# First full version of the DLRM forward kernel: hand-synchronised gather, pairwise-interaction and streamed-weight MLP pipeline on five engines

A Trainium2 kernel in raw Bass, reviewed for correctness before it was run.

## The reference

~~~python
import numpy as np
import jax
import jax.numpy as jnp
def _softmax(x, axis=-1):
    return jax.nn.softmax(x, axis=axis)
def _gelu(x):
    return jax.nn.gelu(x, approximate=True)
def _silu(x):
    return jax.nn.silu(x)
def _sigmoid(x):
    return jax.nn.sigmoid(x)
def _layernorm(x, axis=-1, eps=1e-05):
    m = jnp.mean(x, axis=axis, keepdims=True)
    v = jnp.var(x, axis=axis, keepdims=True)
    return (x - m) / jnp.sqrt(v + eps)
def _scatter_add(tgt, idx, src, axis=0):
    return tgt.at[idx].add(src)
def _segment_sum(src, seg, n):
    return jax.ops.segment_sum(src, seg, n)
kernel_name = 'mk_rec_standalone_d1_rec_r8_401c7f'
def setup_inputs(seed: int=0):
    np.random.seed(seed)
    _w = jnp.asarray
    def _rec_inputs():
        import jax
        import jax.numpy as jnp
        _rk = jax.random.key(seed)
        r_numerical_input = -0.00338568 + 1.0005 * jax.random.normal(jax.random.fold_in(_rk, 1), (2048, 13), jnp.float32)
        r_categorical_inputs = jnp.stack([jax.random.randint(jax.random.fold_in(jax.random.fold_in(_rk, 2), 0), (2048,), 2, 12500, jnp.int32), jax.random.randint(jax.random.fold_in(jax.random.fold_in(_rk, 2), 1), (2048,), 1, 99999, jnp.int32), jax.random.randint(jax.random.fold_in(jax.random.fold_in(_rk, 2), 2), (2048,), 0, 12500, jnp.int32), jax.random.randint(jax.random.fold_in(jax.random.fold_in(_rk, 2), 3), (2048,), 5, 12500, jnp.int32), jax.random.randint(jax.random.fold_in(jax.random.fold_in(_rk, 2), 4), (2048,), 20, 99993, jnp.int32), jax.random.randint(jax.random.fold_in(jax.random.fold_in(_rk, 2), 5), (2048,), 0, 99993, jnp.int32), jax.random.randint(jax.random.fold_in(jax.random.fold_in(_rk, 2), 6), (2048,), 2, 99999, jnp.int32), jax.random.randint(jax.random.fold_in(jax.random.fold_in(_rk, 2), 7), (2048,), 2, 99995, jnp.int32), jax.random.randint(jax.random.fold_in(jax.random.fold_in(_rk, 2), 8), (2048,), 0, 99999, jnp.int32), jax.random.randint(jax.random.fold_in(jax.random.fold_in(_rk, 2), 9), (2048,), 2, 99986, jnp.int32), jax.random.randint(jax.random.fold_in(jax.random.fold_in(_rk, 2), 10), (2048,), 4, 99999, jnp.int32), jax.random.randint(jax.random.fold_in(jax.random.fold_in(_rk, 2), 11), (2048,), 15, 99999, jnp.int32), jax.random.randint(jax.random.fold_in(jax.random.fold_in(_rk, 2), 12), (2048,), 0, 99989, jnp.int32), jax.random.randint(jax.random.fold_in(jax.random.fold_in(_rk, 2), 13), (2048,), 5, 99990, jnp.int32), jax.random.randint(jax.random.fold_in(jax.random.fold_in(_rk, 2), 14), (2048,), 2, 99996, jnp.int32), jax.random.randint(jax.random.fold_in(jax.random.fold_in(_rk, 2), 15), (2048,), 3, 99994, jnp.int32), jax.random.randint(jax.random.fold_in(jax.random.fold_in(_rk, 2), 16), (2048,), 0, 99998, jnp.int32), jax.random.randint(jax.random.fold_in(jax.random.fold_in(_rk, 2), 17), (2048,), 13, 99998, jnp.int32), jax.random.randint(jax.random.fold_in(jax.random.fold_in(_rk, 2), 18), (2048,), 10, 12498, jnp.int32), jax.random.randint(jax.random.fold_in(jax.random.fold_in(_rk, 2), 19), (2048,), 0, 99999, jnp.int32), jax.random.randint(jax.random.fold_in(jax.random.fold_in(_rk, 2), 20), (2048,), 0, 99995, jnp.int32), jax.random.randint(jax.random.fold_in(jax.random.fold_in(_rk, 2), 21), (2048,), 1, 99998, jnp.int32), jax.random.randint(jax.random.fold_in(jax.random.fold_in(_rk, 2), 22), (2048,), 1, 99997, jnp.int32), jax.random.randint(jax.random.fold_in(jax.random.fold_in(_rk, 2), 23), (2048,), 2, 99989, jnp.int32), jax.random.randint(jax.random.fold_in(jax.random.fold_in(_rk, 2), 24), (2048,), 6, 12500, jnp.int32), jax.random.randint(jax.random.fold_in(jax.random.fold_in(_rk, 2), 25), (2048,), 2, 99995, jnp.int32)], axis=1)
        return (r_numerical_input, r_categorical_inputs)
    r_numerical_input, r_categorical_inputs = _rec_inputs()
    def _L0_rec_setup():
        import jax, jax.numpy as jnp
        import numpy as np
        B = 2048
        NUM_DENSE = 13
        NUM_TABLES = 26
        VOCAB = 12500
        D = 128
        BOT = [512, 256, 128]
        TOP = [1024, 1024, 512, 256, 1]
        TOP_IN = 27 * 26 // 2 + D + 1
        def _linear_params(key, fan_in, fan_out):
            kw, kb = jax.random.split(key)
            w = jax.random.normal(kw, (fan_out, fan_in), jnp.float32) * np.sqrt(2.0 / (fan_in + fan_out))
            b = jax.random.normal(kb, (fan_out,), jnp.float32) * np.sqrt(1.0 / fan_out)
            return (w, b)
        def _dlrm_forward(numerical_input, categorical_inputs, emb_tables, bot_params, top_params):
            x = numerical_input
            for w, b in bot_params:
                x = jax.nn.relu(x @ w.T + b)
            bottom = x
            emb = jax.vmap(lambda tbl, idx: tbl[idx])(emb_tables, categorical_inputs.T)
            concat = jnp.concatenate([bottom[:, None, :], jnp.transpose(emb, (1, 0, 2))], axis=1)
            inter = jnp.einsum('bnd,bmd->bnm', concat, concat)
            ti, tj = jnp.tril_indices(NUM_TABLES + 1, -1)
            inter_flat = inter[:, ti, tj]
            pad = jnp.zeros((numerical_input.shape[0], 1), dtype=bottom.dtype)
            y = jnp.concatenate([bottom, inter_flat, pad], axis=1)
            for w, b in top_params[:-1]:
                y = jax.nn.relu(y @ w.T + b)
            w, b = top_params[-1]
            return y @ w.T + b
        key = jax.random.key(seed)
        ks = jax.random.split(key, 16)
        numerical_input = jax.random.normal(ks[0], (B, NUM_DENSE), jnp.float32)
        categorical_inputs = jax.random.randint(ks[1], (B, NUM_TABLES), 0, VOCAB, jnp.int64 if jax.config.jax_enable_x64 else jnp.int32)
        bound = np.sqrt(1.0 / VOCAB)
        emb_tables = jax.random.uniform(ks[2], (NUM_TABLES, VOCAB, D), jnp.float32, -bound, bound)
        bw0, bb0 = _linear_params(ks[3], NUM_DENSE, BOT[0])
        bw1, bb1 = _linear_params(ks[4], BOT[0], BOT[1])
        bw2, bb2 = _linear_params(ks[5], BOT[1], BOT[2])
        tw0, tb0 = _linear_params(ks[6], TOP_IN, TOP[0])
        tw0 = tw0.at[:, -1].set(0.0)
        tw1, tb1 = _linear_params(ks[7], TOP[0], TOP[1])
        tw2, tb2 = _linear_params(ks[8], TOP[1], TOP[2])
        tw3, tb3 = _linear_params(ks[9], TOP[2], TOP[3])
        tw4, tb4 = _linear_params(ks[10], TOP[3], TOP[4])
        return dict(numerical_input=numerical_input, categorical_inputs=categorical_inputs, emb_tables=emb_tables, bw0=bw0, bb0=bb0, bw1=bw1, bb1=bb1, bw2=bw2, bb2=bb2, tw0=tw0, tb0=tb0, tw1=tw1, tb1=tb1, tw2=tw2, tb2=tb2, tw3=tw3, tb3=tb3, tw4=tw4, tb4=tb4)
    _L0_rec_all = _L0_rec_setup()
    _L0_rec_in = {k: v for k, v in _L0_rec_all.items() if k in ('emb_tables', 'bw0', 'bb0', 'bw1', 'bb1', 'bw2', 'bb2', 'tw0', 'tb0', 'tw1', 'tb1', 'tw2', 'tb2', 'tw3', 'tb3', 'tw4', 'tb4')}
    del _L0_rec_all
    return {'r_numerical_input': r_numerical_input, 'r_categorical_inputs': r_categorical_inputs, 'L0_rec_emb_tables': _L0_rec_in['emb_tables'], 'L0_rec_bw0': _L0_rec_in['bw0'], 'L0_rec_bb0': _L0_rec_in['bb0'], 'L0_rec_bw1': _L0_rec_in['bw1'], 'L0_rec_bb1': _L0_rec_in['bb1'], 'L0_rec_bw2': _L0_rec_in['bw2'], 'L0_rec_bb2': _L0_rec_in['bb2'], 'L0_rec_tw0': _L0_rec_in['tw0'], 'L0_rec_tb0': _L0_rec_in['tb0'], 'L0_rec_tw1': _L0_rec_in['tw1'], 'L0_rec_tb1': _L0_rec_in['tb1'], 'L0_rec_tw2': _L0_rec_in['tw2'], 'L0_rec_tb2': _L0_rec_in['tb2'], 'L0_rec_tw3': _L0_rec_in['tw3'], 'L0_rec_tb3': _L0_rec_in['tb3'], 'L0_rec_tw4': _L0_rec_in['tw4'], 'L0_rec_tb4': _L0_rec_in['tb4']}
def reference(r_numerical_input, r_categorical_inputs, L0_rec_emb_tables, L0_rec_bw0, L0_rec_bb0, L0_rec_bw1, L0_rec_bb1, L0_rec_bw2, L0_rec_bb2, L0_rec_tw0, L0_rec_tb0, L0_rec_tw1, L0_rec_tb1, L0_rec_tw2, L0_rec_tb2, L0_rec_tw3, L0_rec_tb3, L0_rec_tw4, L0_rec_tb4):
    import jax
    import jax.numpy as jnp
    def _L0_rec_ref(numerical_input, categorical_inputs, emb_tables, bw0, bb0, bw1, bb1, bw2, bb2, tw0, tb0, tw1, tb1, tw2, tb2, tw3, tb3, tw4, tb4):
        import jax, jax.numpy as jnp
        import numpy as np
        B = 2048
        NUM_DENSE = 13
        NUM_TABLES = 26
        VOCAB = 12500
        D = 128
        BOT = [512, 256, 128]
        TOP = [1024, 1024, 512, 256, 1]
        TOP_IN = 27 * 26 // 2 + D + 1
        def _linear_params(key, fan_in, fan_out):
            kw, kb = jax.random.split(key)
            w = jax.random.normal(kw, (fan_out, fan_in), jnp.float32) * np.sqrt(2.0 / (fan_in + fan_out))
            b = jax.random.normal(kb, (fan_out,), jnp.float32) * np.sqrt(1.0 / fan_out)
            return (w, b)
        def _dlrm_forward(numerical_input, categorical_inputs, emb_tables, bot_params, top_params):
            x = numerical_input
            for w, b in bot_params:
                x = jax.nn.relu(x @ w.T + b)
            bottom = x
            emb = jax.vmap(lambda tbl, idx: tbl[idx])(emb_tables, categorical_inputs.T)
            concat = jnp.concatenate([bottom[:, None, :], jnp.transpose(emb, (1, 0, 2))], axis=1)
            inter = jnp.einsum('bnd,bmd->bnm', concat, concat)
            ti, tj = jnp.tril_indices(NUM_TABLES + 1, -1)
            inter_flat = inter[:, ti, tj]
            pad = jnp.zeros((numerical_input.shape[0], 1), dtype=bottom.dtype)
            y = jnp.concatenate([bottom, inter_flat, pad], axis=1)
            for w, b in top_params[:-1]:
                y = jax.nn.relu(y @ w.T + b)
            w, b = top_params[-1]
            return y @ w.T + b
        bot = [(bw0, bb0), (bw1, bb1), (bw2, bb2)]
        top = [(tw0, tb0), (tw1, tb1), (tw2, tb2), (tw3, tb3), (tw4, tb4)]
        return _dlrm_forward(numerical_input, categorical_inputs, emb_tables, bot, top)
    y = _L0_rec_ref(r_numerical_input, r_categorical_inputs, L0_rec_emb_tables, L0_rec_bw0, L0_rec_bb0, L0_rec_bw1, L0_rec_bb1, L0_rec_bw2, L0_rec_bb2, L0_rec_tw0, L0_rec_tb0, L0_rec_tw1, L0_rec_tb1, L0_rec_tw2, L0_rec_tb2, L0_rec_tw3, L0_rec_tb3, L0_rec_tw4, L0_rec_tb4)
    return y
_drawn_inputs = setup_inputs
def setup_inputs(seed=0):
    import zlib
    import numpy as np
    out = dict(_drawn_inputs(seed))
    spreads = {}
    factors = {}
    for name, (base, spread) in spreads.items():
        noise = np.random.default_rng([zlib.crc32(name.encode()), seed]).standard_normal(out[name].shape)
        drawn = base * np.exp(spread * noise) if base else spread * noise
        out[name] = jnp.asarray(drawn.astype(out[name].dtype))
    for name, factor in factors.items():
        out[name] = (out[name] * factor).astype(out[name].dtype)
    return out
~~~

## The kernel

A first version; none has passed the check yet.

The kernel computes the whole DLRM forward pass in four batch tiles of 512. The next tile's embedding gathers and pairwise dot products overlap the current tile's top MLP. Dense layers keep near-fp32 accuracy by splitting each operand into a float32r high part and remainder and summing three products. Weights for two large layers stream through a two-slot ring, and Scalar, Vector and TensorE walk the same step list under counting semaphores.

~~~python
from contextlib import ExitStack
import concourse.bass as bass
from concourse import mybir
ALU = mybir.AluOpType
ACT = mybir.ActivationFunctionType
F32 = mybir.dt.float32
F32R = mybir.dt.float32r
I32 = mybir.dt.int32
P = 128
BATCH = 2048
TILE = 512
TILES = BATCH // TILE
UNITS = TILE // P
TABLES = 26
VOCAB = 12500
D = 128
ITEMS = TABLES + 1
ITEM_PITCH = 32
PAIRS = ITEMS * (ITEMS - 1) // 2
TOP_IN = D + PAIRS + 1
DENSE = 13
S = 4
GRAM_M = (S - 1) * ITEM_PITCH + ITEMS
COLS = ITEMS - 1
CHUNK = 4
CHUNKS = -(-TABLES // CHUNK)
WIDTH = [min(CHUNK, TABLES - CHUNK * k) for k in range(CHUNKS)]
GRAMS = 4
FWDS = -(-COLS // CHUNK)
PAIR_TILES = 3
PAIR_ROWS = [P, P, PAIRS + 1 - 2 * P]
TP_FWD = UNITS * CHUNKS
TP_BACK = TP_FWD + FWDS
TP_USES = TP_BACK + PAIR_TILES
GP_USES = UNITS * GRAMS
BOT_SIZES = [512, 256, 128]
BOT_BLOCKS = 7
NB = TILES * BOT_BLOCKS
BOT_SPLIT = 6
L0, L1, L2, L3, L4 = 0, 8, 16, 20, 22
BLOCKS = 24
SPLIT_BLOCKS = 22
STREAM = 12
RAW_HEAD = 10
RAWC = 1024
TP_ENGINE = ["D" if c % 3 == 2 else "A" for c in range(TP_FWD)] + ["D"] * FWDS + ["B"] * PAIR_TILES
def used(engine, r):
    return sum(e in (engine, "B") for e in TP_ENGINE[:r + 1])
TPA, TPD = used("A", TP_USES), used("D", TP_USES)
def pair_at(n):
    return sum(ITEMS - 1 - i for i in range(n))
def front_steps():
    steps = []
    for u in range(UNITS):
        for k in range(CHUNKS):
            steps.append(("chunk", CHUNKS * u + k))
            if u and k in (1, 2, 4, 5):
                steps.append(("gram", GRAMS * (u - 1) + [1, 2, 4, 5].index(k)))
    return steps + [("gram", GRAMS * (UNITS - 1) + h) for h in range(GRAMS)]
def head_schedule():
    def bottoms(a):
        return [("bottom", t, b) for b in range(BOT_BLOCKS) for t in (a, a + 1)]
    steps = [("raw", r) for r in range(4)] + bottoms(0) + [("raw", 4)]
    front = front_steps()
    late = bottoms(2)
    for i, b in enumerate(late):
        if i % 2 == 0:
            steps.append(front.pop(0))
        steps.append(b)
        if i in (2, 4, 6, 8, 10):
            steps.append(("raw", 5 + (i - 2) // 2))
    steps += [("split", 0), ("split", 1)] + front
    steps += [("fwd", f) for f in range(FWDS)] + [("back", k) for k in range(PAIR_TILES)]
    return steps + [("x0",)]
def body_schedule(with_front):
    cost = [1] * 8 + [2] * 12
    front = front_steps() if with_front else []
    lead, spread = 3, 19.0
    steps, total = [], sum(cost[:19])
    done, put, whole = 0, 0, len(front)
    def feed(upto):
        nonlocal put
        while put < upto and front:
            steps.append(front.pop(0))
            put += 1
    feed(lead)
    for b in range(20):
        if b == 18:
            feed(whole)
        steps.append(("block", b))
        if L1 <= b < L3 and (with_front or b - L1 < STREAM - 2):
            steps.append(("split", b - L1 + 2))
        done += cost[b]
        feed(lead + int((whole - lead) * done / (total - 2)))
        if with_front and b == 18:
            steps += [("fwd", f) for f in range(4)]
    if with_front:
        steps += [("fwd", f) for f in range(4, FWDS)]
    steps += [("block", 20), ("block", 21)]
    if with_front:
        steps += [("back", k) for k in range(PAIR_TILES)] + [("x0",)]
    return steps + [("block", 22), ("block", 23)]
def dlrm(nc, idx, xt, bw0, bw1, bw2, bias, w4, b4, wt0, wt3, wstream, tables, y):
    head, body, tail = head_schedule(), body_schedule(True), body_schedule(False)
    with ExitStack() as ctx:
        def sb(name, shape, dt):
            return ctx.enter_context(nc.sbuf_tensor(name, shape, dt))
        def sem(name):
            return ctx.enter_context(nc.semaphore(name))
        W0 = sb("W0", [P, 2, 4, 1024], F32R)
        W3 = sb("W3", [P, 2, RAWC], F32R)
        W4 = sb("W4", [P, 2, 2], F32R)
        Wring = sb("Wring", [P, 2, 2, RAWC], F32R)
        raw = sb("raw", [P, 2, RAWC], F32)
        w4raw = sb("w4raw", [P, 2], F32)
        A = sb("A", [P, 16, TILE], F32R)
        B = sb("B", [P, 16, TILE], F32R)
        staged = sb("staged", [P, TILE], F32)
        bottom_out = sb("bottom_out", [P, BATCH], F32)
        biases = sb("biases", [P, 29], F32)
        bias4 = sb("bias4", [1, 1], F32)
        ys = sb("ys", [1, TILE], F32)
        G = sb("G", [P, TABLES * D], F32)
        E = sb("E", [P, 2, P, ITEM_PITCH], F32)
        X = sb("X", [P, COLS, P], F32)
        Z = sb("Z", [P, S, PAIRS + 1], F32)
        ident = sb("ident", [P, P], F32)
        idx_all = sb("idx_all", [P, TILES * UNITS * TABLES], I32)
        idx_unit = sb("idx_unit", [P, 2, TABLES], I32)
        tp = ctx.enter_context(nc.psum_tensor("tp", [P, 2, 512], F32))
        gp = ctx.enter_context(nc.psum_tensor("gp", [P, 2, 2, 512], F32))
        mp = ctx.enter_context(nc.psum_tensor("mp", [P, 2, 512], F32))
        XS = B[:, 8:12, :].rearrange("p a b -> p (a b)")
        BW0 = B[:, 12, :]
        idx_landed = sem("idx_landed")
        small_landed = sem("small_landed")
        raw_landed = [sem(f"raw_landed{i}") for i in range(2)]
        table_offsets = sem("table_offsets")
        consts = sem("consts")
        pads = sem("pads")
        idx_step = sem("idx_step")
        idx_ready = sem("idx_ready")
        idx_copied = sem("idx_copied")
        gathered = [sem(f"gathered{k}") for k in range(CHUNKS)]
        w_hi, w_lo, w4_ready = sem("w_hi"), sem("w_lo"), sem("w4_ready")
        w4_hi = sem("w4_hi")
        tp_done, tp_act, tp_dve = sem("tp_done"), sem("tp_act"), sem("tp_dve")
        item0 = sem("item0")
        gp_done, gp_act, gp_dve = sem("gp_done"), sem("gp_act"), sem("gp_dve")
        x0_hi, x0_lo = sem("x0_hi"), sem("x0_lo")
        block_done = sem("block_done")
        h_hi, h_staged, h_lo = sem("h_hi"), sem("h_staged"), sem("h_lo")
        y_stored = sem("y_stored")
        block = ctx.enter_context(nc.Block())
        def bottom_number(t, b):
            return (t // 2) * 2 * BOT_BLOCKS + 2 * b + t % 2
        def bottom_splits(n):
            full, rest = divmod(n + 1, 2 * BOT_BLOCKS)
            return full * 2 * BOT_SPLIT + min(rest, 2 * BOT_SPLIT)
        def top_splits(T, b):
            return TILES * BOT_SPLIT + SPLIT_BLOCKS * T + b + 1
        def raw_number(T, k):
            return RAW_HEAD + STREAM * T + k
        @block.sync
        def _(sp):
            sp.dma_start(idx_all[:], idx).then_inc(idx_landed, 16)
            loads = [(raw[0:96, 0, 0:512], bw0), (raw[0:96, 1, :], xt[0]),
                     (raw[:, 0, :], bw1), (raw[:, 1, 0:256], bw2), (raw[0:96, 0, :], xt[1])]
            loads += [(raw[:, (5 + k) % 2, :], wt0[:, k, :]) for k in range(4)]
            loads += [(raw[:, 1, :], wt3)]
            for r, (dst, src) in enumerate(loads):
                if r >= 2:
                    sp.wait_ge(w_lo, r - 1)
                sp.dma_start(dst, src).then_inc(raw_landed[r % 2], 16)
                if r == 1:
                    sp.dma_start(biases[:], bias).then_inc(small_landed, 16)
                    sp.dma_start(w4raw[:], w4).then_inc(small_landed, 16)
                    sp.dma_start(bias4[:], b4).then_inc(small_landed, 16)
            for k in range(2):
                sp.wait_ge(w_lo, raw_number(0, k) - 1)
                sp.dma_start(raw[:, k, :], wstream[k]).then_inc(raw_landed[k], 16)
            def reload(T, k):
                sp.wait_ge(w_lo, raw_number(T, k) + 1)
                sp.dma_start(raw[:, k % 2, :], wstream[(k + 2) % STREAM]).then_inc(raw_landed[k % 2], 16)
            def store(T):
                sp.wait_ge(h_lo, NB + BLOCKS * (T + 1))
                sp.dma_start(y[0:1, bass.ds(T * TILE, TILE)], ys[:]).then_inc(y_stored, 16)
            with sp.Fori(0, TILES - 1) as T:
                for k in range(STREAM):
                    reload(T, k)
                store(T)
            for k in range(STREAM - 2):
                reload(TILES - 1, k)
            store(TILES - 1)
            sp.wait_ge(y_stored, 16 * TILES)
        @block.gpsimd
        def _(pool):
            offs = X[:, 0:4, :].rearrange("p a b -> p (a b)").bitcast(I32)[:, 0:TILES * UNITS * TABLES]
            pool.iota(offs.rearrange("p (a t) -> p a t", t=TABLES), pattern=[[0, TILES * UNITS], [VOCAB, TABLES]],
                      base=0, channel_multiplier=0).then_inc(table_offsets, 1)
            pool.memset(ident[:], 0.0).then_inc(consts, 1)
            pool.wait_ge(consts, 1)
            pool.affine_select(out=ident[:], in_=ident[:], compare_op=ALU.not_equal, fill=1.0, base=0,
                               pattern=[[-1, P]], channel_multiplier=1).then_inc(consts, 1)
            pool.wait_ge(idx_ready, 1)
            def copy_indices(U, par):
                pool.tensor_copy(idx_unit[:, par, :], idx_all[:, bass.ds(U * TABLES, TABLES)]).then_inc(idx_copied, 1)
                pool.wait_ge(idx_copied, U + 1)
            def gather_unit(T, u):
                U = UNITS * T + u
                for k in range(CHUNKS):
                    if u > 0:
                        pool.wait_ge(tp_done, TP_USES * T + CHUNKS * (u - 1) + k + 1)
                    if k == 0:
                        copy_indices(U, u % 2)
                    for i in range(WIDTH[k]):
                        t = CHUNK * k + i
                        pool.indirect_dma_start(G[:, t * D:(t + 1) * D], None, tables,
                                                bass.IndirectOffsetOnAxis(idx_unit[:, u % 2, t:t + 1], 0)
                                                ).then_inc(gathered[k], 16)
            gather_unit(0, 0)
            pool.memset(E[:, :, :, ITEMS:ITEM_PITCH], 0.0).then_inc(pads, 1)
            with pool.Fori(0, TILES - 1) as T:
                for u in range(1, UNITS + 1):
                    gather_unit(T, u)
            for u in range(1, UNITS):
                gather_unit(TILES - 1, u)
        def item0_source(T, j):
            tile = bottom_out[:, bass.ds(T * TILE, TILE)]
            return tile.rearrange("d (s j g) -> d j g s", s=S, j=UNITS)[:, j]
        def gram_copy(s, r):
            rows = ITEM_PITCH if s < S - 1 else ITEMS
            j, h = divmod(r, GRAMS)
            src = gp[32 * s:32 * s + rows, r % 2, :, 0:4 * S * COLS]
            src = src.rearrange("p b (i c) -> p b i c", c=S * COLS)[:, :, :, s * COLS:(s + 1) * COLS]
            dst = X[32 * s:32 * s + rows, :, 32 * j + 8 * h:32 * j + 8 * h + 8]
            return dst.rearrange("p n (b i) -> p b i n", b=2), src
        def chunk_copy(c):
            u, k = divmod(c, CHUNKS)
            dst = E[:, u % 2, :, 1 + CHUNK * k:1 + CHUNK * k + WIDTH[k]].rearrange("d p i -> d i p")
            return dst, tp[:, c % 2, 0:WIDTH[k] * P].rearrange("d (i p) -> d i p", i=WIDTH[k])
        def out_tiles(b):
            if b < L1:
                return A[:, b], A[:, 8 + b], 7 + b
            if b < L2:
                return B[:, b - L1], B[:, 8 + b - L1], 7 + b
            if b < L3:
                return A[:, b - L2], A[:, 4 + b - L2], 7 + b
            return B[:, 8 + b - L3], B[:, 10 + b - L3], 7 + b
        def bottom_tiles(t, b):
            if b < 4:
                return A[:, 8 * (t % 2) + b], A[:, 8 * (t % 2) + 4 + b], b
            return B[:, 4 * (t % 2) + b - 4], B[:, 4 * (t % 2) + b - 2], b
        def raw_parts(r):
            if r == 0:
                return raw[0:96, 0, 0:512], BW0[0:96], BW0, (32, 64)
            if r in (1, 4):
                half = XS[:, RAWC * (r // 4):RAWC * (r // 4 + 1)]
                return raw[0:96, r % 2, :], half[0:96], half, (64, 96)
            if r == 2:
                return raw[:, 0, :], Wring[:, 0, 0, :], Wring[:, 0, 1, :], (0, P)
            if r == 3:
                return raw[:, 1, 0:256], Wring[:, 1, 0, 0:256], Wring[:, 1, 1, 0:256], (0, P)
            if r < 9:
                return raw[:, r % 2, :], W0[:, 0, r - 5], W0[:, 1, r - 5], (0, P)
            return raw[:, 1, :], W3[:, 0], W3[:, 1], (0, P)
        def split_free(T, k):
            if isinstance(T, int) and T == 0 and k < 2:
                return NB
            return NB + BLOCKS * T + (L1 + k - 2 if k >= 2 else L1 + k - 2 + STREAM - BLOCKS) + 1
        @block.scalar
        def _(act):
            def relu_hi(dst, bank, col, done, n_split):
                act.wait_ge(block_done, done)
                act.activation(dst, mp[:, bank, :], ACT.Relu, bias=biases[:, col:col + 1]).then_inc(h_hi, 1)
            def step(kind, T, TF, *a):
                if kind == "raw":
                    r, = a
                    act.wait_ge(raw_landed[r % 2], 16 * (r // 2 + 1))
                    src, hi, _, _ = raw_parts(r)
                    act.activation(hi, src, ACT.Copy).then_inc(w_hi, 1)
                    if r == 3:
                        act.activation(W4[:, 0], w4raw[:], ACT.Copy).then_inc(w4_hi, 1)
                elif kind == "split":
                    k = a[0] % STREAM
                    TW = T if a[0] < STREAM else T + 1
                    act.wait_ge(raw_landed[k % 2], 16 * ((RAW_HEAD + k) // 2 + STREAM // 2 * TW + 1))
                    act.wait_ge(block_done, split_free(TW, k))
                    act.activation(Wring[:, k % 2, 0], raw[:, k % 2], ACT.Copy).then_inc(w_hi, 1)
                elif kind == "bottom":
                    t, b = a
                    n = bottom_number(t, b)
                    if b < BOT_SPLIT:
                        hi, _, col = bottom_tiles(t, b)
                        relu_hi(hi, n % 2, col, n + 1, None)
                elif kind == "block":
                    b, = a
                    if b < L4:
                        hi, _, col = out_tiles(b)
                        relu_hi(hi, b % 2, col, NB + BLOCKS * T + b + 1, None)
                elif kind == "chunk":
                    c, = a
                    u, k = divmod(c, CHUNKS)
                    if k == 0:
                        act.wait_ge(tp_done, TP_USES * TF + c + 1)
                        act.wait_ge(h_lo, 13 if isinstance(TF, int) else NB)
                        act.activation(E[:, u % 2, :, 0].rearrange("d (g s) -> d g s", s=S),
                                       item0_source(TF, u), ACT.Copy).then_inc(item0, 1)
                    if TP_ENGINE[c] == "A":
                        act.wait_ge(tp_done, TP_USES * TF + c + 1)
                        dst, src = chunk_copy(c)
                        act.activation(dst, src, ACT.Copy).then_inc(tp_act, 1)
                elif kind == "gram":
                    r, = a
                    act.wait_ge(gp_done, GP_USES * TF + r + 1)
                    for s in range(2):
                        dst, src = gram_copy(s, r)
                        last = act.activation(dst, src, ACT.Copy)
                    last.then_inc(gp_act, 1)
                elif kind == "back":
                    k, = a
                    act.wait_ge(tp_done, TP_USES * TF + TP_BACK + k + 1)
                    act.activation(B[0:PAIR_ROWS[k], 1 + k], tp[0:PAIR_ROWS[k], (TP_BACK + k) % 2], ACT.Copy
                                   ).then_inc(tp_act, 1)
                elif kind == "x0":
                    act.activation(B[:, 0], bottom_out[:, bass.ds(TF * TILE, TILE)], ACT.Copy).then_inc(x0_hi, 1)
            act.wait_ge(small_landed, 48)
            for kind, *a in head:
                step(kind, 0, 0, *a)
            with act.Fori(0, TILES - 1) as T:
                for kind, *a in body:
                    step(kind, T, T + 1, *a)
            for kind, *a in tail:
                step(kind, TILES - 1, None, *a)
        @block.vector
        def _(dve):
            def minus_hi(dst, full, hi):
                return dve.tensor_tensor(dst, full, hi.bitcast(F32), ALU.subtract)
            def relu_lo(hi, lo, bank, col, done, n_split):
                dve.wait_ge(block_done, done)
                dve.tensor_scalar(staged[:], mp[:, bank, :], biases[:, col:col + 1], 0.0, ALU.add, ALU.max
                                  ).then_inc(h_staged, 1)
                dve.wait_ge(h_staged, n_split)
                dve.wait_ge(h_hi, n_split)
                minus_hi(lo, staged[:], hi).then_inc(h_lo, 1)
            def step(kind, T, TF, *a):
                if kind == "raw":
                    r, = a
                    dve.wait_ge(w_hi, r + 1)
                    src, hi, lo, (p0, p1) = raw_parts(r)
                    minus_hi(lo[p0:p1], src[p0:p1], hi[p0:p1]).then_inc(w_lo, 1)
                    if r == 3:
                        dve.wait_ge(w4_hi, 1)
                        minus_hi(W4[:, 1], w4raw[:], W4[:, 0]).then_inc(w4_ready, 1)
                elif kind == "split":
                    k = a[0] % STREAM
                    TW = T if a[0] < STREAM else T + 1
                    dve.wait_ge(w_hi, raw_number(TW, k) + 1)
                    minus_hi(Wring[:, k % 2, 1], raw[:, k % 2], Wring[:, k % 2, 0]).then_inc(w_lo, 1)
                elif kind == "bottom":
                    t, b = a
                    n = bottom_number(t, b)
                    if b < BOT_SPLIT:
                        hi, lo, col = bottom_tiles(t, b)
                        relu_lo(hi, lo, n % 2, col, n + 1, bottom_splits(n))
                    else:
                        dve.wait_ge(block_done, n + 1)
                        dve.tensor_scalar(bottom_out[:, t * TILE:(t + 1) * TILE], mp[:, n % 2, :],
                                          biases[:, 6:7], 0.0, ALU.add, ALU.max).then_inc(h_lo, 1)
                elif kind == "block":
                    b, = a
                    if b < L4:
                        hi, lo, col = out_tiles(b)
                        relu_lo(hi, lo, b % 2, col, NB + BLOCKS * T + b + 1, top_splits(T, b))
                    else:
                        half = b - L4
                        dve.wait_ge(block_done, NB + BLOCKS * T + b + 1)
                        dve.wait_ge(y_stored, 16 * T)
                        dve.tensor_scalar(ys[:, half * 256:(half + 1) * 256], mp[0:1, b % 2, 0:256],
                                          bias4[:], None, ALU.add).then_inc(h_lo, 1)
                elif kind == "chunk":
                    c, = a
                    if TP_ENGINE[c] == "D":
                        dve.wait_ge(tp_done, TP_USES * TF + c + 1)
                        dst, src = chunk_copy(c)
                        dve.tensor_copy(dst, src).then_inc(tp_dve, 1)
                elif kind == "gram":
                    r, = a
                    dve.wait_ge(gp_done, GP_USES * TF + r + 1)
                    for s in range(2, S):
                        dst, src = gram_copy(s, r)
                        last = dve.tensor_copy(dst, src)
                    last.then_inc(gp_dve, 1)
                elif kind == "fwd":
                    f, = a
                    dve.wait_ge(tp_done, TP_USES * TF + TP_FWD + f + 1)
                    for n in range(CHUNK * f, min(CHUNK * f + CHUNK, COLS)):
                        i = n - CHUNK * f
                        src = tp[:, (TP_FWD + f) % 2, i * P:(i + 1) * P].rearrange("q (s m) -> q s m", s=S)
                        at = pair_at(n)
                        last = dve.tensor_copy(Z[:, :, at:at + COLS - n], src[:, :, n + 1:ITEMS])
                    last.then_inc(tp_dve, 1)
                elif kind == "back":
                    k, = a
                    dve.wait_ge(tp_act, TPA * TF + used("A", TP_BACK + k))
                    minus_hi(B[0:PAIR_ROWS[k], 5 + k], tp[0:PAIR_ROWS[k], (TP_BACK + k) % 2],
                             B[0:PAIR_ROWS[k], 1 + k]).then_inc(tp_dve, 1)
                elif kind == "x0":
                    dve.wait_ge(x0_hi, TF + 1)
                    minus_hi(B[:, 4], bottom_out[:, bass.ds(TF * TILE, TILE)], B[:, 0]).then_inc(x0_lo, 1)
            n_idx = TILES * UNITS * TABLES
            scratch = X[:].rearrange("p a b -> p (a b)")
            offs = scratch[:, 0:n_idx].bitcast(I32)
            wrap, clamped = scratch[:, 512:512 + n_idx], scratch[:, 1024:1024 + n_idx]
            dve.wait_ge(idx_landed, 16)
            dve.tensor_scalar(wrap, idx_all[:], 0.0, float(VOCAB), ALU.is_lt, ALU.mult).then_inc(idx_step, 1)
            dve.wait_ge(idx_step, 1)
            dve.tensor_tensor(clamped, wrap, idx_all[:], ALU.add).then_inc(idx_step, 1)
            dve.wait_ge(idx_step, 2)
            dve.tensor_scalar(clamped, clamped, 0.0, float(VOCAB - 1), ALU.max, ALU.min).then_inc(idx_step, 1)
            dve.wait_ge(idx_step, 3)
            dve.wait_ge(table_offsets, 1)
            dve.tensor_tensor(idx_all[:], clamped, offs, ALU.add).then_inc(idx_ready, 1)
            dve.wait_ge(idx_ready, 1)
            dve.memset(X[96:128], 0.0).then_inc(pads, 1)
            dve.memset(Z[:, :, PAIRS:PAIRS + 1], 0.0).then_inc(pads, 1)
            dve.wait_ge(pads, 2)
            dve.wait_ge(small_landed, 48)
            for kind, *a in head:
                step(kind, 0, 0, *a)
            with dve.Fori(0, TILES - 1) as T:
                for kind, *a in body:
                    step(kind, T, T + 1, *a)
            for kind, *a in tail:
                step(kind, TILES - 1, None, *a)
        @block.tensor
        def _(pe):
            def products(bank, k_tiles, width=TILE):
                out = mp[:, bank, 0:width]
                last_k = len(k_tiles) - 1
                for k, (whi, wlo, xhi, xlo, wait) in enumerate(k_tiles):
                    if wait:
                        pe.wait_ge(*wait)
                    o = out[0:whi.shape[1]]
                    pe.matmul(o, whi, xhi, start=(k == 0), stop=False)
                    pe.matmul(o, whi, xlo, start=False, stop=False)
                    last = pe.matmul(o, wlo, xhi, start=False, stop=(k == last_k))
                last.then_inc(block_done, 1)
            def bank_free_transpose(T, r):
                back = r - 2
                if back >= 0:
                    a, d = TPA * T + used("A", back), TPD * T + used("D", back)
                else:
                    a = TPA * T + used("A", back + TP_USES) - TPA
                    d = TPD * T + used("D", back + TP_USES) - TPD
                for s, v in ((tp_act, a), (tp_dve, d)):
                    if not isinstance(v, int) or v > 0:
                        pe.wait_ge(s, v)
            def step(kind, T, TF, *a):
                if kind == "bottom":
                    t, b = a
                    n = bottom_number(t, b)
                    if n >= 2:
                        pe.wait_ge(h_lo, n - 1)
                    if b < 4:
                        pe.wait_ge(w_lo, 2 if t < 2 else 5)
                        pe.matmul(mp[:, n % 2, :], BW0[0:96, b * P:(b + 1) * P],
                                  XS[0:96, t * TILE:(t + 1) * TILE], start=True, stop=True).then_inc(block_done, 1)
                    elif b < 6:
                        m = b - 4
                        pe.wait_ge(w_lo, 3)
                        products(n % 2, [(Wring[:, 0, 0, k * 256 + m * P:k * 256 + (m + 1) * P],
                                          Wring[:, 0, 1, k * 256 + m * P:k * 256 + (m + 1) * P],
                                          *bottom_tiles(t, k)[:2], (h_lo, bottom_number(t, k) + 1)) for k in range(4)])
                    else:
                        pe.wait_ge(w_lo, 4)
                        products(n % 2, [(Wring[:, 1, 0, k * P:(k + 1) * P], Wring[:, 1, 1, k * P:(k + 1) * P],
                                          *bottom_tiles(t, 4 + k)[:2], (h_lo, bottom_number(t, 4 + k) + 1))
                                         for k in range(2)])
                elif kind == "block":
                    b, = a
                    n0 = NB + BLOCKS * T
                    pe.wait_ge(h_lo, n0 + b - 1)
                    def ready(first, k):
                        return (h_lo, n0 + first + k + 1)
                    if b < L1:
                        if b == 0:
                            pe.wait_ge(x0_lo, T + 1)
                            pe.wait_ge(tp_dve, TPD * (T + 1))
                        rows = [P] + PAIR_ROWS
                        products(b % 2, [(W0[0:rows[k], 0, k, b * P:(b + 1) * P], W0[0:rows[k], 1, k, b * P:(b + 1) * P],
                                          B[0:rows[k], k], B[0:rows[k], 4 + k], None) for k in range(4)])
                    elif b < L3:
                        q = b - L1
                        pe.wait_ge(w_lo, raw_number(T, q) + 1)
                        src, first = (A, L0) if b < L2 else (B, L1)
                        start = b in (L1, L2)
                        products(b % 2, [(Wring[:, q % 2, 0, k * P:(k + 1) * P], Wring[:, q % 2, 1, k * P:(k + 1) * P],
                                          src[:, k], src[:, 8 + k], ready(first, k) if start else None)
                                         for k in range(8)])
                    elif b < L4:
                        m = b - L3
                        products(b % 2, [(W3[:, 0, k * 256 + m * P:k * 256 + (m + 1) * P],
                                          W3[:, 1, k * 256 + m * P:k * 256 + (m + 1) * P],
                                          A[:, k], A[:, 4 + k], ready(L2, k) if m == 0 else None) for k in range(4)])
                    else:
                        c = slice((b - L4) * 256, (b - L4 + 1) * 256)
                        products(b % 2, [(W4[:, 0, k:k + 1], W4[:, 1, k:k + 1], B[:, 8 + k, c], B[:, 10 + k, c],
                                          ready(L3, k) if b == L4 else None) for k in range(2)], 256)
                elif kind == "chunk":
                    c, = a
                    u, k = divmod(c, CHUNKS)
                    pe.wait_ge(gathered[k], 16 * WIDTH[k] * (UNITS * TF + u + 1))
                    bank_free_transpose(TF, c)
                    for i in range(WIDTH[k]):
                        t = CHUNK * k + i
                        last = pe.transpose(tp[:, c % 2, i * P:(i + 1) * P], G[:, t * D:(t + 1) * D], ident[:])
                    last.then_inc(tp_done, 1)
                elif kind == "gram":
                    r, = a
                    j, h = divmod(r, GRAMS)
                    if h == 0:
                        pe.wait_ge(tp_act, TPA * TF + used("A", CHUNKS * j + CHUNKS - 1))
                        pe.wait_ge(tp_dve, TPD * TF + used("D", CHUNKS * j + CHUNKS - 1))
                        pe.wait_ge(item0, UNITS * TF + j + 1)
                    if not isinstance(TF, int) or r >= 2:
                        pe.wait_ge(gp_act, GP_USES * TF + r - 1)
                        pe.wait_ge(gp_dve, GP_USES * TF + r - 1)
                    for i in range(8):
                        p = S * (8 * h + i)
                        four = E[:, j % 2, p:p + S, :]
                        last = pe.matmul(gp[0:GRAM_M, r % 2, i // 4, (i % 4) * S * COLS:(i % 4 + 1) * S * COLS],
                                         four.rearrange("d s m -> d (s m)")[:, 0:GRAM_M], four[:, :, 0:COLS],
                                         start=True, stop=True)
                    last.then_inc(gp_done, 1)
                elif kind == "fwd":
                    f, = a
                    if f == 0:
                        pe.wait_ge(gp_act, GP_USES * TF + GP_USES)
                        pe.wait_ge(gp_dve, GP_USES * TF + GP_USES)
                    bank_free_transpose(TF, TP_FWD + f)
                    for n in range(CHUNK * f, min(CHUNK * f + CHUNK, COLS)):
                        i = n - CHUNK * f
                        last = pe.transpose(tp[:, (TP_FWD + f) % 2, i * P:(i + 1) * P], X[:, n, :], ident[:])
                    last.then_inc(tp_done, 1)
                elif kind == "back":
                    k, = a
                    if k == 0:
                        pe.wait_ge(tp_dve, TPD * TF + used("D", TP_BACK - 1))
                    bank_free_transpose(TF, TP_BACK + k)
                    for s in range(S):
                        last = pe.transpose(tp[0:PAIR_ROWS[k], (TP_BACK + k) % 2, s * P:(s + 1) * P],
                                            Z[:, s, k * P:k * P + PAIR_ROWS[k]], ident[:])
                    last.then_inc(tp_done, 1)
            pe.wait_ge(consts, 2)
            pe.wait_ge(pads, 3)
            for kind, *a in head:
                step(kind, 0, 0, *a)
            pe.wait_ge(w_lo, RAW_HEAD)
            pe.wait_ge(w4_ready, 1)
            with pe.Fori(0, TILES - 1) as T:
                for kind, *a in body:
                    step(kind, T, T + 1, *a)
            for kind, *a in tail:
                step(kind, TILES - 1, None, *a)
def kernel(**inputs):
    import numpy as np
    import concourse.bacc as bacc
    from concourse import mybir as mb
    from concourse.bass_utils import run_bass_kernel_spmd
    v = {k.replace("L0_rec_", ""): np.asarray(a) for k, a in inputs.items()}
    idx = v["r_categorical_inputs"].reshape(TILES, S, UNITS, P // S, TABLES).transpose(3, 1, 0, 2, 4)
    xt3 = np.zeros((96, BATCH), np.float32)
    bw03 = np.zeros((96, BOT_SIZES[0]), np.float32)
    for q in range(3):
        xt3[32 * q:32 * q + DENSE] = v["r_numerical_input"].T
        bw03[32 * q:32 * q + DENSE] = v["bw0"].T
    def k_major(w):
        out, k = w.shape
        return w.T.reshape(k // P, P, out).transpose(1, 0, 2)
    def m_blocks(w):
        out, k = w.shape
        return w.reshape(out // P, P, k // P, P).transpose(0, 3, 2, 1).reshape(out // P, P, k)
    order = [D + m * (m - 1) // 2 + n for n in range(COLS) for m in range(n + 1, ITEMS)]
    cols = list(range(D)) + order + [TOP_IN - 1]
    w0 = np.zeros((1024, 4 * P), np.float32)
    w0[:, :TOP_IN] = v["tw0"][:, cols]
    bias = np.concatenate([v[n].reshape(-1, P) for n in ("bb0", "bb1", "bb2", "tb0", "tb1", "tb2", "tb3")]).T
    arrays = {
        "idx": idx.reshape(P, -1),
        "xt": np.stack([xt3[:, :RAWC], xt3[:, RAWC:]]),
        "bw0": bw03,
        "bw1": k_major(v["bw1"]).reshape(P, -1),
        "bw2": k_major(v["bw2"]).reshape(P, -1),
        "bias": bias,
        "w4": v["tw4"].reshape(2, P).T,
        "b4": v["tb4"].reshape(1, 1),
        "wt0": k_major(w0),
        "wt3": k_major(v["tw3"]).reshape(P, -1),
        "wstream": np.concatenate([m_blocks(v["tw1"]), m_blocks(v["tw2"])]),
        "tables": v["emb_tables"].reshape(TABLES * VOCAB, D),
    }
    arrays = {k: np.ascontiguousarray(a) for k, a in arrays.items()}
    nc = bacc.Bacc("TRN2", target_bir_lowering=False, num_devices=1)
    t = {k: nc.dram_tensor(k, a.shape, mb.dt.from_np(a.dtype), kind="ExternalInput").ap() for k, a in arrays.items()}
    y = nc.dram_tensor("y", (1, BATCH), mb.dt.from_np(np.dtype("float32")), kind="ExternalOutput").ap()
    dlrm(nc, t["idx"], t["xt"], t["bw0"], t["bw1"], t["bw2"], t["bias"], t["w4"], t["b4"], t["wt0"], t["wt3"],
         t["wstream"], t["tables"], y)
    r = run_bass_kernel_spmd(nc, [arrays], core_ids=[0])
    return r.results[0]["y"].reshape(BATCH, 1)
~~~

## The check

The check is the build for the chip, then a run in the instruction-level simulator with its race detector on. The run must end, and the outputs must be finite and agree with the reference within bounds. The ways it can end:

A. it passes
B. a data race: two accesses to the same memory (SBUF, PSUM or DRAM) that nothing orders, a PSUM bank conflict among them
C. a semaphore race: a wait that different increments can meet, or an increment or clear that is not ordered with a wait and can change what the wait sees
D. deadlock or hang: instructions wait on each other for ever, whether the build finds the cycle, the simulator stops, or the run times out
E. NaN or inf turns up in an output or on the way
F. wrong values: finite, but they differ from the reference by more than the check allows
G. a read of memory that was never written or still holds another tile's data, or an access out of bounds
H. the build refuses the kernel: no space, an operand or instruction that the hardware rules do not allow, or a check of the builder such as low-precision accumulation
I. the chip stops the program with an error

## The review, before the run

**Start-up semaphores (least trust).** `pads` is the only semaphore incremented by two engines.
- The Vector engine adds one after `dve.memset(X[96:128], 0.0)` and one after the `Z` memset, then runs `dve.wait_ge(pads, 2)`.
- GpSimd adds one after `pool.memset(E[:, :, :, ITEMS:ITEM_PITCH], 0.0)`. That follows `gather_unit(0, 0)`, which needs only `idx_ready`, and `idx_ready` is raised before both Vector memsets.
- Nothing orders the GpSimd increment against the Vector wait. The value 2 can come from both Vector memsets, or from the first one plus GpSimd's.
- The data survive either way. The `X` memset is always included, and `fwd` copies stop at column 350, so they never touch the `Z` pad at 351. The wait is still ambiguous.
- `pe.wait_ge(pads, 3)` needs all three increments and is sound. It also holds every matmul until GpSimd has incremented, so this ambiguity precedes any PSUM traffic.

**PSUM `mp`.** `relu_hi` (Scalar) and `relu_lo` (Vector) both wait for the same `block_done` and read the same whole bank, with no order between them. The Trainium skill's PSUM page counts read against read on one bank and quadrant as a collision. This is a second exposure if the detector checks reads against reads. TensorE rewrites are guarded: block n waits `h_lo >= n-1`, and `h_lo` follows `h_hi`. NB=28 and BLOCKS=24 are even, so bank parity holds across tiles.

**`tp` and `gp`.** There are 38 transpose uses per tile, with TPA=22 and TPD=19. `bank_free_transpose` waits for use r-2, and its wrap-around gives non-positive values at T=0, which are skipped. `gp` has 16 uses and waits `16*TF + r - 1`. Scalar reads quadrants 0 and 1, Vector reads 2 and 3. Safe.

**Raw and ring buffers.** Load r waits `w_lo >= r-1`, so each buffer has one load in flight on its own semaphore. Stream loads number 2+36+10=48=4×12. `split_free` names the block that last read the slot: L1+k-2 for k≥2, and block 18+k of the previous tile for k<2. Safe.

**Gathers.** Each chunk waits for `16*WIDTH[k]*(U+1)`, which needs every DMA. `G` is rewritten only after `tp_done`. `idx_unit` parity is reused only after unit u-2 has landed, proved through TensorE's order. Safe.

**A and B reuse.** `back` and `x0` write B[0..7] after Scalar and Vector have waited for block 21, so L2's reads are finished. L3 outputs use B[8..11]. L0 of the next tile writes A after blocks 20 and 21. Safe.

**Counts and progress.** `h_hi` and `h_staged` gain 24 bottom splits plus 22 per tile, matching `top_splits`. `h_lo` gains 28+24 per tile. The y store and `y_stored` alternate. Scalar, Vector and TensorE follow one list with dependencies pointing backwards, and `store(T)` delays no needed reload. No deadlock found.

**Layouts.** Partition p=4g+s maps to batch column 128s+32u+g in the index reshape, `item0_source`, X and Z. `order` matches the tril index m(m-1)/2+n. The 29 bias columns and 12 weight blocks agree. Indices are wrapped and clamped, and stay below 2^24.

**Initialisation.** E pads, X rows 123–127 and Z column 351 are zeroed. The 96-row contraction reads only loaded rows.

**Space and numerics.** The listed tensors need about 206 KiB per partition against about 208 usable, per the Trainium skill's SBUF page. PSUM uses exactly eight banks. Hi·hi, hi·lo and lo·hi are summed in fp32, so accuracy should be ample. The one-column float32r weights of L4 are a small build risk.

The start-up `pads` wait is the place that fits a failure best. Its looseness is harmless to the values, but a detector that requires each wait to have one determined set of increments must reject it.

Chances: A 0.24, B 0.17, C 0.44, D 0.03, E 0.01, F 0.03, G 0.02, H 0.05, I 0.01.

Forecast: C

## The result

The version failed with a semaphore race.

~~~text
SemaphoreRace: Pool (I-259) increments semaphore 106:pads from 2 to 3 and is not ordered after DVE (I-1623)'s wait for it >= 2, which can be met by DVE (I-1619) (incremented it to 1), DVE (I-1620) (incremented it to 2) and also by DVE (I-1619) (incremented it to 1) and this update: on hardware the wait may pass after either.
~~~

## The repair

A later version passed the same check. Against the failing version:

~~~diff
--- before.py
+++ after.py
@@ -115,11 +115,10 @@
         w4raw = sb("w4raw", [P, 2], F32)
         A = sb("A", [P, 16, TILE], F32R)
         B = sb("B", [P, 16, TILE], F32R)
-        staged = sb("staged", [P, TILE], F32)
+        staged = sb("staged", [P, 2, TILE], F32)
         bottom_out = sb("bottom_out", [P, BATCH], F32)
         biases = sb("biases", [P, 29], F32)
         bias4 = sb("bias4", [1, 1], F32)
-        ys = sb("ys", [1, TILE], F32)
         G = sb("G", [P, TABLES * D], F32)
         E = sb("E", [P, 2, P, ITEM_PITCH], F32)
         X = sb("X", [P, COLS, P], F32)
@@ -137,10 +136,11 @@
         raw_landed = [sem(f"raw_landed{i}") for i in range(2)]
         table_offsets = sem("table_offsets")
         consts = sem("consts")
-        pads = sem("pads")
+        pads, e_pads = sem("pads"), sem("e_pads")
         idx_step = sem("idx_step")
         idx_ready = sem("idx_ready")
         idx_copied = sem("idx_copied")
+        gather_turn = sem("gather_turn")
         gathered = [sem(f"gathered{k}") for k in range(CHUNKS)]
         w_hi, w_lo, w4_ready = sem("w_hi"), sem("w_lo"), sem("w4_ready")
         w4_hi = sem("w4_hi")
@@ -149,7 +149,7 @@
         gp_done, gp_act, gp_dve = sem("gp_done"), sem("gp_act"), sem("gp_dve")
         x0_hi, x0_lo = sem("x0_hi"), sem("x0_lo")
         block_done = sem("block_done")
-        h_hi, h_staged, h_lo = sem("h_hi"), sem("h_staged"), sem("h_lo")
+        block_emptied, h_lo = sem("block_emptied"), sem("h_lo")
         y_stored = sem("y_stored")
         block = ctx.enter_context(nc.Block())
         def bottom_number(t, b):
@@ -182,17 +182,14 @@
             def reload(T, k):
                 sp.wait_ge(w_lo, raw_number(T, k) + 1)
                 sp.dma_start(raw[:, k % 2, :], wstream[(k + 2) % STREAM]).then_inc(raw_landed[k % 2], 16)
-            def store(T):
-                sp.wait_ge(h_lo, NB + BLOCKS * (T + 1))
-                sp.dma_start(y[0:1, bass.ds(T * TILE, TILE)], ys[:]).then_inc(y_stored, 16)
             with sp.Fori(0, TILES - 1) as T:
                 for k in range(STREAM):
                     reload(T, k)
-                store(T)
             for k in range(STREAM - 2):
                 reload(TILES - 1, k)
-            store(TILES - 1)
-            sp.wait_ge(y_stored, 16 * TILES)
+            sp.wait_ge(block_emptied, NB + BLOCKS * TILES)
+            sp.dma_start(y, bottom_out[0:1, :]).then_inc(y_stored, 16)
+            sp.wait_ge(y_stored, 16)
         @block.gpsimd
         def _(pool):
             offs = X[:, 0:4, :].rearrange("p a b -> p (a b)").bitcast(I32)[:, 0:TILES * UNITS * TABLES]
@@ -206,6 +203,7 @@
             def copy_indices(U, par):
                 pool.tensor_copy(idx_unit[:, par, :], idx_all[:, bass.ds(U * TABLES, TABLES)]).then_inc(idx_copied, 1)
                 pool.wait_ge(idx_copied, U + 1)
+                pool.sem_inc(gather_turn, 1)
             def gather_unit(T, u):
                 U = UNITS * T + u
                 for k in range(CHUNKS):
@@ -213,13 +211,15 @@
                         pool.wait_ge(tp_done, TP_USES * T + CHUNKS * (u - 1) + k + 1)
                     if k == 0:
                         copy_indices(U, u % 2)
+                    else:
+                        pool.sem_inc(gather_turn, 1)
                     for i in range(WIDTH[k]):
                         t = CHUNK * k + i
                         pool.indirect_dma_start(G[:, t * D:(t + 1) * D], None, tables,
                                                 bass.IndirectOffsetOnAxis(idx_unit[:, u % 2, t:t + 1], 0)
                                                 ).then_inc(gathered[k], 16)
             gather_unit(0, 0)
-            pool.memset(E[:, :, :, ITEMS:ITEM_PITCH], 0.0).then_inc(pads, 1)
+            pool.memset(E[:, :, :, ITEMS:ITEM_PITCH], 0.0).then_inc(e_pads, 1)
             with pool.Fori(0, TILES - 1) as T:
                 for u in range(1, UNITS + 1):
                     gather_unit(T, u)
@@ -270,9 +270,13 @@
             return NB + BLOCKS * T + (L1 + k - 2 if k >= 2 else L1 + k - 2 + STREAM - BLOCKS) + 1
         @block.scalar
         def _(act):
-            def relu_hi(dst, bank, col, done, n_split):
+            def relu_hi(hi, bank, col, done, n_split, par):
                 act.wait_ge(block_done, done)
-                act.activation(dst, mp[:, bank, :], ACT.Relu, bias=biases[:, col:col + 1]).then_inc(h_hi, 1)
+                act.activation(hi, mp[:, bank, :], ACT.Relu, bias=biases[:, col:col + 1])
+                if not isinstance(n_split, int) or n_split > 2:
+                    act.wait_ge(h_lo, n_split - 2)
+                act.activation(staged[:, par], mp[:, bank, :], ACT.Relu, bias=biases[:, col:col + 1]
+                               ).then_inc(block_emptied, 1)
             def step(kind, T, TF, *a):
                 if kind == "raw":
                     r, = a
@@ -292,18 +296,26 @@
                     n = bottom_number(t, b)
                     if b < BOT_SPLIT:
                         hi, _, col = bottom_tiles(t, b)
-                        relu_hi(hi, n % 2, col, n + 1, None)
+                        relu_hi(hi, n % 2, col, n + 1, bottom_splits(n), (bottom_splits(n) - 1) % 2)
+                    else:
+                        act.wait_ge(block_done, n + 1)
+                        act.activation(bottom_out[:, t * TILE:(t + 1) * TILE], mp[:, n % 2, :], ACT.Relu,
+                                       bias=biases[:, 6:7]).then_inc(block_emptied, 1)
                 elif kind == "block":
                     b, = a
                     if b < L4:
                         hi, _, col = out_tiles(b)
-                        relu_hi(hi, b % 2, col, NB + BLOCKS * T + b + 1, None)
+                        relu_hi(hi, b % 2, col, NB + BLOCKS * T + b + 1, top_splits(T, b), b % 2)
+                    else:
+                        act.wait_ge(block_done, NB + BLOCKS * T + b + 1)
+                        act.activation(bottom_out[0:1, bass.ds(T * TILE + (b - L4) * 256, 256)],
+                                       mp[0:1, b % 2, 0:256], ACT.Identity, bias=bias4[:]).then_inc(block_emptied, 1)
                 elif kind == "chunk":
                     c, = a
                     u, k = divmod(c, CHUNKS)
                     if k == 0:
                         act.wait_ge(tp_done, TP_USES * TF + c + 1)
-                        act.wait_ge(h_lo, 13 if isinstance(TF, int) else NB)
+                        act.wait_ge(block_emptied, 13 if isinstance(TF, int) else NB)
                         act.activation(E[:, u % 2, :, 0].rearrange("d (g s) -> d g s", s=S),
                                        item0_source(TF, u), ACT.Copy).then_inc(item0, 1)
                     if TP_ENGINE[c] == "A":
@@ -336,13 +348,9 @@
         def _(dve):
             def minus_hi(dst, full, hi):
                 return dve.tensor_tensor(dst, full, hi.bitcast(F32), ALU.subtract)
-            def relu_lo(hi, lo, bank, col, done, n_split):
-                dve.wait_ge(block_done, done)
-                dve.tensor_scalar(staged[:], mp[:, bank, :], biases[:, col:col + 1], 0.0, ALU.add, ALU.max
-                                  ).then_inc(h_staged, 1)
-                dve.wait_ge(h_staged, n_split)
-                dve.wait_ge(h_hi, n_split)
-                minus_hi(lo, staged[:], hi).then_inc(h_lo, 1)
+            def take_lo(hi, lo, emptied, par):
+                dve.wait_ge(block_emptied, emptied)
+                minus_hi(lo, staged[:, par], hi).then_inc(h_lo, 1)
             def step(kind, T, TF, *a):
                 if kind == "raw":
                     r, = a
@@ -361,23 +369,13 @@
                     t, b = a
                     n = bottom_number(t, b)
                     if b < BOT_SPLIT:
-                        hi, lo, col = bottom_tiles(t, b)
-                        relu_lo(hi, lo, n % 2, col, n + 1, bottom_splits(n))
-                    else:
-                        dve.wait_ge(block_done, n + 1)
-                        dve.tensor_scalar(bottom_out[:, t * TILE:(t + 1) * TILE], mp[:, n % 2, :],
-                                          biases[:, 6:7], 0.0, ALU.add, ALU.max).then_inc(h_lo, 1)
+                        hi, lo, _ = bottom_tiles(t, b)
+                        take_lo(hi, lo, n + 1, (bottom_splits(n) - 1) % 2)
                 elif kind == "block":
                     b, = a
                     if b < L4:
-                        hi, lo, col = out_tiles(b)
-                        relu_lo(hi, lo, b % 2, col, NB + BLOCKS * T + b + 1, top_splits(T, b))
-                    else:
-                        half = b - L4
-                        dve.wait_ge(block_done, NB + BLOCKS * T + b + 1)
-                        dve.wait_ge(y_stored, 16 * T)
-                        dve.tensor_scalar(ys[:, half * 256:(half + 1) * 256], mp[0:1, b % 2, 0:256],
-                                          bias4[:], None, ALU.add).then_inc(h_lo, 1)
+                        hi, lo, _ = out_tiles(b)
+                        take_lo(hi, lo, NB + BLOCKS * T + b + 1, b % 2)
                 elif kind == "chunk":
                     c, = a
                     if TP_ENGINE[c] == "D":
@@ -461,7 +459,7 @@
                     t, b = a
                     n = bottom_number(t, b)
                     if n >= 2:
-                        pe.wait_ge(h_lo, n - 1)
+                        pe.wait_ge(block_emptied, n - 1)
                     if b < 4:
                         pe.wait_ge(w_lo, 2 if t < 2 else 5)
                         pe.matmul(mp[:, n % 2, :], BW0[0:96, b * P:(b + 1) * P],
@@ -471,18 +469,18 @@
                         pe.wait_ge(w_lo, 3)
                         products(n % 2, [(Wring[:, 0, 0, k * 256 + m * P:k * 256 + (m + 1) * P],
                                           Wring[:, 0, 1, k * 256 + m * P:k * 256 + (m + 1) * P],
-                                          *bottom_tiles(t, k)[:2], (h_lo, bottom_number(t, k) + 1)) for k in range(4)])
+                                          *bottom_tiles(t, k)[:2], (h_lo, bottom_splits(bottom_number(t, k)))) for k in range(4)])
                     else:
                         pe.wait_ge(w_lo, 4)
                         products(n % 2, [(Wring[:, 1, 0, k * P:(k + 1) * P], Wring[:, 1, 1, k * P:(k + 1) * P],
-                                          *bottom_tiles(t, 4 + k)[:2], (h_lo, bottom_number(t, 4 + k) + 1))
+                                          *bottom_tiles(t, 4 + k)[:2], (h_lo, bottom_splits(bottom_number(t, 4 + k))))
                                          for k in range(2)])
                 elif kind == "block":
                     b, = a
                     n0 = NB + BLOCKS * T
-                    pe.wait_ge(h_lo, n0 + b - 1)
+                    pe.wait_ge(block_emptied, n0 + b - 1)
                     def ready(first, k):
-                        return (h_lo, n0 + first + k + 1)
+                        return (h_lo, top_splits(T, first + k))
                     if b < L1:
                         if b == 0:
                             pe.wait_ge(x0_lo, T + 1)
@@ -553,7 +551,8 @@
                                             Z[:, s, k * P:k * P + PAIR_ROWS[k]], ident[:])
                     last.then_inc(tp_done, 1)
             pe.wait_ge(consts, 2)
-            pe.wait_ge(pads, 3)
+            pe.wait_ge(pads, 2)
+            pe.wait_ge(e_pads, 1)
             for kind, *a in head:
                 step(kind, 0, 0, *a)
             pe.wait_ge(w_lo, RAW_HEAD)
~~~

## Which parts matter

Each of these was run through the same check:

- the repair without its part at lines 474 to 556 (from `*bottom_tiles(t, k)[:2], (h_lo, bottom_number(t, k) + 1)) for k in ran`) of the failing version: deadlocked ("DeadlockException: Deadlock detected! / simulate(): machine quiescent with 29 timeline(s) still parked — deadlock: /   core 0 I-1027: parked on SemWait { wait: SyncWait { sync_type: semaphore, id: 132, ant_name: Some("block_done"), wait_mode: sem_ge_imm, wait_value: Some(1), wait_reg: None }, receive_overhead_ns: 8 }")

## Why

**The fault.** One counter, `pads`, is raised by two engines, and one of those engines waits for less than the total.

The Vector engine raises it twice:

`dve.memset(X[96:128], 0.0).then_inc(pads, 1)`

`dve.memset(Z[:, :, PAIRS:PAIRS + 1], 0.0).then_inc(pads, 1)`

It then runs `dve.wait_ge(pads, 2)`. GpSimd raises the same counter once, after `gather_unit(0, 0)`:

`pool.memset(E[:, :, :, ITEMS:ITEM_PITCH], 0.0).then_inc(pads, 1)`

The last wait on another engine on GpSimd's path to that line is `pool.wait_ge(idx_ready, 1)`. The Vector engine raises `idx_ready` before either of its memsets. With u = 0 the `tp_done` wait in `gather_unit` is skipped, and `idx_copied` is GpSimd's own counter. So no later Vector event holds GpSimd back, and its increment may come before or after the Vector wait passes.

**The message.** In the simulated run the Vector memsets took `pads` to 1 and 2, and GpSimd took it from 2 to 3. That order is not forced. The tool names the other sum: the first Vector increment (I-1619) plus Pool's I-259 also make 2. The wait I-1623 therefore does not say which two memsets have finished.

The TensorE wait, `pe.wait_ge(pads, 3)`, is not ambiguous. Three increments exist and it needs all of them.

**What removes it.** The repair declares `pads, e_pads = sem("pads"), sem("e_pads")`. The E memset increments `e_pads`, and TensorE waits `pe.wait_ge(pads, 2)` and `pe.wait_ge(e_pads, 1)`. Only the Vector engine now raises `pads`, so 2 can only mean both of its memsets. This is a cure, because the wait now means what it says, and TensorE still waits for all three memsets.

**The run of parts.** The repair without its part at lines 474 to 556 keeps `pe.wait_ge(pads, 3)`, while `pads` now stops at 2.
- In code order that wait stands before TensorE's first matmul, which is the first increment of `block_done`.
- Scalar's first `relu_hi` waits for `block_done` to reach 1, which is the value in the deadlock text. So Scalar waits for TensorE, and TensorE waits for a third `pads` increment that no longer exists.
- The text prints one of 29 parked timelines, so TensorE's own position is inferred from the code.

The same part also holds the `h_lo` targets rewritten with `bottom_splits` and `top_splits`. They are needed because the repair no longer raises `h_lo` for blocks that have no low part. With the old target, bottom block (2, 4) would wait for 21 when only 20 low parts precede it. That point comes later than the stop shown. The run therefore proves that the part is needed alongside the rest of the repair, not that each of its lines is.

**What has nothing to do with this message.**
- `staged` gains a second slot, and `block_emptied` replaces `h_hi` and `h_staged`.
- Scalar now does all reads of `mp`. In the failing version Scalar and Vector read the same `mp` bank with no order between them.
- `ys` is dropped, and one store is made from `bottom_out`.
- `gather_turn` is incremented, and no wait on it is shown.

**Not settled.** The tool message shows one finding. No run applies the `e_pads` split alone, so whether the other changes were needed for the check to pass is open. A narrower repair of this message is that split, with the two TensorE waits; by the code, `dve.wait_ge(pads, 3)` would also remove the second sum (neither was run alone).

## On a chip

By the code, no wrong value would follow from this wait: the early sum still includes the X memset, only the Z column 351 memset could be outstanding, the `fwd` copies never write that column, and TensorE waits for all three increments before it reads Z. The wait would be ambiguous on a chip too, as the tool message says, but for this wait only the checker objects. The `mp` reads are another matter: the Trainium skill's PSUM page records ScalarE and VectorE reads that overlap on one bank and quadrant as a collision error, with mostly wrong data, so this version is not shown to be safe on a chip. No chip run is shown.

## The review in hindsight

The review was right in letter and in place. The deciding step was to list who increments `pads` and from which point GpSimd can run: "That follows `gather_unit(0, 0)`, which needs only `idx_ready`, and `idx_ready` is raised before both Vector memsets." From that it drew the two sums, "both Vector memsets, or from the first one plus GpSimd's", which are the two the tool prints.

It also kept apart two questions that are easily merged: whether the data survive, and whether the wait has one meaning. Having found the data safe, it still ranked the semaphore race first. It noted that `pe.wait_ge(pads, 3)` holds every matmul until after this point, so a possible finding on the `mp` banks would come later.

The concurrent Scalar and Vector reads of `mp` that it listed as a second exposure are gone in the repair. No run shows whether the check would have reported them.

## What to carry to other kernels

For each semaphore, list every engine and every DMA that increments it, then test each wait below the full total: if an increment from another producer can arrive before the wait passes and help make up the value, the check can reject it even when no data go wrong, as it did here. A semaphore for each producer, or a wait for the full total, are the repairs to consider first; several DMAs in flight on one semaphore mix in the same way even when one engine issues them. When a counter is split or its increments are thinned out, recheck every wait on it in the same edit; the run that kept the old TensorE waits of lines 474 to 556 deadlocked.
